# A change to a kernel

A Trainium2 kernel in raw Bass. Each change is traced through the code before it is run; then its result is given, and at the end why.

## The inputs

From the reference program:

~~~python
kernel_name = 'mk_xattn_ffn_d1_seqx_r4_04f980'
~~~

The reference program's inputs, by name, type and shape:

~~~text
x: float32 [4, 512, 512]
itok_BxS_13_99985: int32 [4, 512]
ctx_2048: float32 [4, 512, 512]
L0_ffn_weight: float32 [512, 512]
L0_ffn_bias: float32 [512]
~~~

## The kernel

This version passes the check below. Parts that the changes do not touch are left out, as marked.

~~~python
from contextlib import ExitStack
import concourse.bass as bass
from concourse import mybir
P = 128
LOG_P = 7
D = 512
KD = D // P
E = 4
VOCAB = 25000
PER_EXPERT = VOCAB // E
T = 4 * 512
NC = T // P
NT = T // P
NI = NT + E - 1
NIP = NI + 1
EPS = 1e-5
POOL_CHUNKS = 3
LAG = E + 1
LOOP_FROM, LOOP_TO = LAG + 3, NI - 3
LAST = NI + 2
def xattn_ffn(nc, x, token_ids, ctx_w, weight, bias, out):
    f32, f32r, f16, i32 = mybir.dt.float32, mybir.dt.float32r, mybir.dt.float16, mybir.dt.int32
    ALU, ACT, AX = mybir.AluOpType, mybir.ActivationFunctionType, mybir.AxisListType
    ctx = ExitStack()
    with ctx:
        def sb(name, shape, dt=f32):
            return ctx.enter_context(nc.sbuf_tensor(name, shape, dt))
        def sem(name):
            return ctx.enter_context(nc.semaphore(name))
        def bank(name):
            return ctx.enter_context(nc.psum_tensor(name, [P, D], f32))
        ps_hT, ps_z, ps_gT, ps_y = bank("ps_hT"), bank("ps_z"), bank("ps_gT"), bank("ps_y")
        ps_h2T, ps_m = bank("ps_h2T"), bank("ps_m")
# ... lines 34 to 38 left out
        half_sign = sb("half_sign", [P, KD, D], f32r)
        alpha2 = sb("alpha2", [P, D])
        bias_bc = sb("bias_bc", [P, D])
# ... lines 42 to 45 left out
        before = sb("before", [P, P], f16)
# ... lines 47 to 76 left out
        item_expert = sb("item_expert", [P, NIP], i32)
# ... lines 78 to 80 left out
        item_tile = sb("item_tile", [P, NIP], i32)
# ... lines 82 to 85 left out
        xs = sb("xs", [P, NT * D])
# ... lines 87 to 89 left out
        rs1, rs2 = sb("rs1", [P, 1]), sb("rs2", [P, 1])
        rs1_in = sb("rs1_in", [P, 1])
        nm1, nm2 = sb("nm1", [P, 1]), sb("nm2", [P, 1])
        h, h2 = sb("h", [P, D]), sb("h2", [P, D])
        hT_hi, hT_lo = sb("hT_hi", [P, D], f32r), sb("hT_lo", [P, D], f32r)
        silu, gu = sb("silu", [P, D]), sb("gu", [P, D])
        gT_hi, gT_lo = sb("gT_hi", [P, D], f32r), sb("gT_lo", [P, D], f32r)
        h2T_hi, h2T_lo = sb("h2T_hi", [P, D], f32r), sb("h2T_lo", [P, D], f32r)
        scaled = sb("scaled", [P, D])
        out_rows = [sb("out_rows0", [P, D]), sb("out_rows1", [P, D])]
        out_idx = [sb("out_idx0", [P, 1], i32), sb("out_idx1", [P, 1], i32)]
        s_bn1, s_stats1 = sem("s_bn1"), sem("s_stats1")
        s_var1, s_rs1, s_rs1_in = sem("s_var1"), sem("s_rs1"), sem("s_rs1_in")
        s_const1, s_h = sem("s_const1"), sem("s_h")
        s_hT_ps, s_hT_hi, s_hT_lo = sem("s_hT_ps"), sem("s_hT_hi"), sem("s_hT_lo")
        s_z, s_silu, s_gu = sem("s_z"), sem("s_silu"), sem("s_gu")
        s_gT_ps, s_gT_hi, s_gT_lo = sem("s_gT_ps"), sem("s_gT_hi"), sem("s_gT_lo")
        s_y, s_x1 = sem("s_y"), sem("s_x1")
        s_bn2, s_stats2 = sem("s_bn2"), sem("s_stats2")
        s_var2, s_rs2 = sem("s_var2"), sem("s_rs2")
        s_const2, s_h2 = sem("s_const2"), sem("s_h2")
        s_h2T_ps, s_h2T_hi, s_h2T_lo = sem("s_h2T_ps"), sem("s_h2T_hi"), sem("s_h2T_lo")
        s_m, s_scaled, s_xb, s_out, s_out_idx = sem("s_m"), sem("s_scaled"), sem("s_xb"), sem("s_out"), sem("s_out_idx")
        s_scattered = [sem("s_scattered0"), sem("s_scattered1")]
        EARLY = LOOP_FROM + 3
        s_rows = [sem(f"s_rows{j}") for j in range(EARLY)]
        s_rows_rest = sem("s_rows_rest")
        s_tid, s_bias = sem("s_tid"), sem("s_bias")
        s_nat = [sem(f"s_nat{w}") for w in range(E + 1)]
        s_ident, s_filled, s_masks, s_iotas = sem("s_ident"), sem("s_filled"), sem("s_masks"), sem("s_iotas")
        s_prep_ps, s_prep_hi, s_prep_lo = sem("s_prep_ps"), sem("s_prep_hi"), sem("s_prep_lo")
        s_row_abs, s_abs_bc, s_alpha_ps, s_alpha = sem("s_row_abs"), sem("s_abs_bc"), sem("s_alpha_ps"), sem("s_alpha")
        s_lane_hot, s_table = sem("s_lane_hot"), sem("s_table")
        s_waited = sem("s_waited")
        s_route = sem("s_route")
        s_chunk_ps, s_rank_ps, s_slot_ps = sem("s_chunk_ps"), sem("s_rank_ps"), sem("s_slot_ps")
        s_token_of, s_item_tile = sem("s_token_of"), sem("s_item_tile")
        s_item_expert, s_in_item = sem("s_item_expert"), sem("s_in_item")
        R = {name: n + 1 for n, name in enumerate((
            "ones", "reached0", "reached_end", "reached1", "reached2", "reached3", "onehot", "chunk_sum",
            "rank", "first_i", "slot", "last_i", "lane_i", "tile_i", "first", "lane", "tile", "first_tile",
            "end_tile", "lane_hot", "tile_hot", "touched", "tile_val", "items_of", "from0", "from1", "from2", "from3",
            "shift", "shift_step", "at_least", "item_expert_f", "shift_at", "item_shift", "item_tile_f",
            "past_end", "item_row", "row_at_least", "row_expert"))}
        WEIGHT = E
        PREPS = {0: 2, 1: 3, 3: WEIGHT}
        FIRST_HALF, SECOND_HALF = range(KD // 2), range(KD // 2, KD)
        prep_order = [(w, k) for w in (0, 1, *PREPS.values()) for k in range(KD)]
        prep_no = {wk: n for n, wk in enumerate(prep_order)}
        prep_banks = [*ps_prep, ps_z, ps_gT, ps_y, ps_m, ps_h2T, ps_prep[0]] + 3 * [*ps_prep, ps_m, ps_h2T]
        def prep_out(n, bank):
            return max((m + 1 for m in range(n) if prep_banks[m] is bank), default=0)
        def tile_of(buf, j):
            return buf[:, bass.ds(j * D, D)]
        def fixed(i):
            return isinstance(i, int)
        def has(j, n):
            return not fixed(j) or 0 <= j < n
        def at_least(eng, s, n):
            if not fixed(n) or n > 0:
                eng.wait_ge(s, n)
        def waited(eng):
            eng.sem_inc(s_waited, 1)
        def load(eng, table, j, top):
            return eng.value_load(table[0:1, bass.ds(j, 1)], min_val=0, max_val=top)
        def iterate(eng, body):
            for i in range(0, LOOP_FROM):
                body(i)
            with eng.Fori(LOOP_FROM, LOOP_TO) as i:
                body(i)
            for i in range(LOOP_TO, LAST + 1):
                body(i)
        block = ctx.enter_context(nc.Block())
        @block.sync
        def _(sp):
            sp.dma_start(tid[:], token_ids.rearrange("(p c) -> p c", p=P)).then_inc(s_tid, 16)
            for w in (0, 1, 2, 3, WEIGHT):
                if w == 3:
                    sp.wait_ge(s_rows[2], 16)
                src = weight if w == WEIGHT else ctx_w[w]
                sp.dma_start(nat[:, w], src.rearrange("(b p) d -> p b d", p=P)).then_inc(s_nat[w], 16)
            sp.dma_start(bias_bc[:], bias.partition_broadcast(P)).then_inc(s_bias, 16)
        @block.gpsimd
        def _(pool):
# ... lines 174 to 178 left out
            g.memset(minus_half[:], -0.5).then_inc(s_masks, 1)
            pool.wait_ge(s_filled, 3)
            g.affine_select(out=before[:], in_=before[:], compare_op=ALU.is_gt, fill=0.0, base=0,
                            pattern=[[1, P]], channel_multiplier=-1).then_inc(s_masks, 1)
# ... lines 183 to 190 left out
            def gather(j):
                pool.indirect_dma_start(
                    out=xs[:, j * D:(j + 1) * D], out_offset=None, in_=x,
                    in_offset=bass.IndirectOffsetOnAxis(ap=token_of[:, j:j + 1], axis=0))\
                    .then_inc(s_rows[j] if j < EARLY else s_rows_rest, 16)
            def power(j, mv, var, rs, s_stats, s_var, s_rs, s_used):
                at_least(pool, s_stats, j + 1)
                waited(pool)
                g.tensor_scalar(var[:], mv[:, 1:2], EPS, None, ALU.add).then_inc(s_var, 1)
                pool.wait_ge(s_var, j + 1)
                at_least(pool, s_used, j)
                g.tensor_tensor(rs[:], var[:], minus_half[:], ALU.pow).then_inc(s_rs, 1)
                pool.wait_ge(s_rs, j + 1)
                waited(pool)
            def constants1(j):
                power(j, mv1, var1, rs1, s_stats1, s_var1, s_rs1, s_h)
                g.tensor_tensor(rs1_in[:], rs1[:], in_item[:, bass.ds(j, 1)], ALU.mult).then_inc(s_rs1_in, 1)
                pool.wait_ge(s_rs1_in, j + 1)
                waited(pool)
                g.tensor_scalar(nm1[:], mv1[:, 0:1], rs1_in[:], -1.0, ALU.mult, ALU.mult).then_inc(s_const1, 1)
            def constants2(j):
                power(j, mv2, var2, rs2, s_stats2, s_var2, s_rs2, s_h2)
                g.tensor_scalar(nm2[:], mv2[:, 0:1], rs2[:], -1.0, ALU.mult, ALU.mult).then_inc(s_const2, 1)
            def finish(j, half):
                if not fixed(j) or j >= 2:
                    pool.wait_ge(s_scattered[half], (j - half) * 8)
                g.tensor_copy(out_idx[half][:], token_of[:, bass.ds(j, 1)]).then_inc(s_out_idx, 1)
                if not fixed(j) or j < NT - 1:
                    at_least(pool, s_scaled, j + 1)
                    at_least(pool, s_xb, j + 1)
                    g.tensor_tensor(out_rows[half][:], tile_of(xs, j), scaled[:], ALU.add).then_inc(s_out, 1)
                pool.wait_ge(s_out, j + 1)
                pool.wait_ge(s_out_idx, j + 1)
                waited(pool)
                pool.indirect_dma_start(
                    out=out, out_offset=bass.IndirectOffsetOnAxis(ap=out_idx[half][:], axis=0),
                    in_=out_rows[half][:], in_offset=None).then_inc(s_scattered[half], 16)
            pool.wait_ge(s_route, R["tile"])
            pool.wait_ge(s_iotas, 4)
            for c in range(NC - POOL_CHUNKS, NC):
                last = g.tensor_scalar(lane_hot[:, c], iota_lane[:], lane[:, c:c + 1], None, ALU.is_equal)
            last.then_inc(s_lane_hot, 1)
            pool.wait_ge(s_token_of, 1)
            for j in range(3):
                gather(j)
            pool.wait_ge(s_in_item, 1)
            constants1(0)
            gather(3)
            constants1(1)
            gather(4)
            gather(5)
            pool.wait_ge(s_bias, 16)
            def body(i, half):
                if has(i + 2, NI):
                    constants1(i + 2)
                if has(i - LAG - 1, NT):
                    finish(i - LAG - 1, half)
                if fixed(i):
                    for j in range(6 + i * 4, min(NT, 10 + i * 4)):
                        gather(j)
                if has(i - LAG + 1, NT):
                    j = i - LAG + 1
                    constants2(j)
                    at_least(pool, s_h2, j + 1)
                    waited(pool)
                    g.tensor_tensor(tile_of(xs, j), tile_of(xs, j), bias_bc[:], ALU.add).then_inc(s_xb, 1)
            for i in range(0, LOOP_FROM):
                body(i, i % 2)
            with pool.Fori(LOOP_FROM, LOOP_TO, 2) as i:
                body(i, 0)
                body(i + 1, 1)
            for i in range(LOOP_TO, LAST + 1):
                body(i, i % 2)
            for half in range(2):
                pool.wait_ge(s_scattered[half], 16 * (NT // 2))
        @block.scalar
        def _(act):
            a = nc.scalar
            def prep_hi(w, blocks=range(KD)):
                if w == WEIGHT:
                    return
                for k in blocks:
                    n = prep_no[w, k]
                    act.wait_ge(s_prep_ps, n + 1)
                    at = (w * KD + k) * D
                    a.activation(ct_hi[:, at:at + D], prep_banks[n][:], ACT.Copy).then_inc(s_prep_hi, 1)
            def norm1(j):
                tile = load(act, item_tile, j, NT - 1)
                at_least(act, s_const1, j + 1)
                at_least(act, s_hT_ps, j)
                a.activation(h[:], tile_of(xs, tile), ACT.Identity, bias=nm1[:], scale=rs1_in[:]).then_inc(s_h, 1)
            def body(i):
                if has(i, NI):
                    if fixed(i) and i == 0:
                        act.wait_ge(s_table, 1)
                    at_least(act, s_z, i + 1)
                    a.activation(silu[:], ps_z[:], ACT.Silu).then_inc(s_silu, 1)
                if has(i - LAG, NT):
                    j = i - LAG
                    at_least(act, s_h2T_ps, j + 1)
                    at_least(act, s_m, j)
                    a.activation(h2T_hi[:], ps_h2T[:], ACT.Copy).then_inc(s_h2T_hi, 1)
                if has(i + 1, NI):
                    at_least(act, s_hT_ps, i + 2)
                    a.activation(hT_hi[:], ps_hT[:], ACT.Copy).then_inc(s_hT_hi, 1)
                if fixed(i) and i in PREPS:
                    prep_hi(PREPS[i])
                if has(i + 2, NI):
                    norm1(i + 2)
                if has(i, NI):
                    at_least(act, s_gT_ps, i + 1)
                    a.activation(gT_hi[:], ps_gT[:], ACT.Copy).then_inc(s_gT_hi, 1)
                if has(i - LAG + 1, NT):
                    j = i - LAG + 1
                    at_least(act, s_const2, j + 1)
                    at_least(act, s_h2T_ps, j)
                    a.activation(h2[:], tile_of(xs, j), ACT.Identity, bias=nm2[:], scale=rs2[:]).then_inc(s_h2, 1)
                if fixed(i) and i in (1, 2):
                    act.wait_ge(s_nat[WEIGHT], 16)
                    for b in (FIRST_HALF, SECOND_HALF)[i - 1]:
                        a.activation(silu[:], nat[:, WEIGHT, b], ACT.Abs,
                                     accum_out=row_abs[:, b:b + 1]).then_inc(s_row_abs, 1)
                        act.wait_ge(s_row_abs, b + 1)
                if fixed(i) and i == LAG - 1:
                    act.wait_ge(s_alpha_ps, 1)
                    a.activation(alpha2[:], ps_prep[1][:], ACT.Copy).then_inc(s_alpha, 1)
            act.wait_ge(s_route, R["ones"])
            a.activation(silu[:, 0:1], ones[:, 0:1], ACT.Silu).then_inc(s_table, 1)
            prep_hi(0)
            prep_hi(1, range(KD - 1))
            act.wait_ge(s_item_tile, 1)
            norm1(0)
            act.wait_ge(s_hT_ps, 1)
            a.activation(hT_hi[:], ps_hT[:], ACT.Copy).then_inc(s_hT_hi, 1)
            norm1(1)
            prep_hi(1, range(KD - 1, KD))
            iterate(act, body)
        @block.vector
        def _(dve):
            v = nc.vector
            def step(name, ins):
                ins.then_inc(s_route, 1)
            def after(name):
                dve.wait_ge(s_route, R[name])
            def by_item(ap, n):
                return ap.unsqueeze(1).broadcast_to([P, n, NIP])
            def by_expert(ap, n):
                return ap.unsqueeze(2).broadcast_to([P, n, NIP])
            def over_experts(ap):
                return ap.rearrange("p e t -> p t e")
# ... lines 341 to 393 left out
            step("at_least", v.tensor_tensor(at_least_e[:], by_item(iota_item[:], E - 1),
                                             by_expert(item_from[:, 1:E], E - 1), ALU.is_ge))
# ... lines 396 to 399 left out
            step("item_shift", v.tensor_reduce(item_shift[:], over_experts(shift_at[:]), AX.X, ALU.add))
            v.tensor_copy(item_expert[:], item_expert_f[:]).then_inc(s_item_expert, 1)
            after("item_shift")
            step("item_tile_f", v.tensor_tensor(item_tile_f[:], item_shift[:], iota_item[:], ALU.add))
# ... lines 404 to 406 left out
            after("past_end")
            v.tensor_tensor(item_tile[:], item_tile_f[:], past_end[:], ALU.add).then_inc(s_item_tile, 1)
            after("item_row")
            step("row_at_least", v.tensor_tensor(row_at_least[:], by_item(item_row[:], E),
# ... lines 411 to 414 left out
            v.tensor_tensor(in_item[:], row_expert[:], item_expert_f[:], ALU.is_equal).then_inc(s_in_item, 1)
            def prep_lo(w, blocks=range(KD)):
                for k in blocks:
                    n = prep_no[w, k]
                    if w == WEIGHT:
                        dve.wait_ge(s_prep_ps, n + 1)
                        v.tensor_scalar(half_sign[:, k], prep_banks[n][:], 0.0, -0.5, ALU.is_ge, ALU.add)\
                         .then_inc(s_prep_lo, 1)
                    else:
                        dve.wait_ge(s_prep_hi, n + 1)
                        at = (w * KD + k) * D
                        v.tensor_tensor(ct_lo[:, at:at + D], prep_banks[n][:], ct_hi[:, at:at + D].bitcast(f32),
                                        ALU.subtract).then_inc(s_prep_lo, 1)
            def stats1(j, tile):
                if fixed(j) and j < EARLY:
                    dve.wait_ge(s_rows[j], 16)
                at_least(dve, s_stats1, j)
                waited(dve)
                v.bn_stats(bn1[:], tile_of(xs, tile)).then_inc(s_bn1, 1)
                dve.wait_ge(s_bn1, j + 1)
                at_least(dve, s_const1, j)
                waited(dve)
                v.bn_aggr(mv1[:], bn1[:]).then_inc(s_stats1, 1)
            def rest(lo, ps, hi, s_hi, s_lo, j):
                at_least(dve, s_hi, j + 1)
                v.tensor_tensor(lo[:], ps[:], hi[:].bitcast(f32), ALU.subtract).then_inc(s_lo, 1)
            def residual(j, tile):
                at_least(dve, s_h, min(j + E, NI) if fixed(j) else j + E)
                at_least(dve, s_x1, j)
                at_least(dve, s_y, j + 1)
                v.tensor_tensor(tile_of(xs, tile), ps_y[:], tile_of(xs, tile), ALU.add).then_inc(s_x1, 1)
            def stats2(j):
                dve.wait_ge(s_x1, j + E)
                at_least(dve, s_stats2, j)
                waited(dve)
                v.bn_stats(bn2[:], tile_of(xs, j)).then_inc(s_bn2, 1)
                dve.wait_ge(s_bn2, j + 1)
                at_least(dve, s_const2, j)
                waited(dve)
                v.bn_aggr(mv2[:], bn2[:]).then_inc(s_stats2, 1)
            def body(i):
                last_item_first = fixed(i) and i == NI
                next_tile = load(dve, item_tile, i + 3, NT - 1) if has(i + 3, NI) else None
                prev_tile = load(dve, item_tile, i - 1, NT - 1) if has(i - 1, NI) else None
                if has(i - LAG - 1, NT):
                    j = i - LAG - 1
                    if fixed(j) and j == 0:
                        dve.wait_ge(s_alpha, 1)
                    at_least(dve, s_m, j + 1)
                    at_least(dve, s_out, j)
                    v.tensor_tensor(scaled[:], ps_m[:], alpha2[:], ALU.mult).then_inc(s_scaled, 1)
                    if fixed(j) and j == NT - 1:
                        half = j % 2
                        dve.wait_ge(s_scaled, NT)
                        dve.wait_ge(s_xb, NT)
                        dve.wait_ge(s_scattered[half], 16 * (j // 2))
                        v.tensor_tensor(out_rows[half][:], tile_of(xs, j), scaled[:], ALU.add).then_inc(s_out, 1)
                if fixed(i) and i == LAG - 1:
                    for b in range(KD):
                        dve.wait_ge(s_row_abs, b + 1)
                        v.tensor_scalar(abs_bc[:, b], ones[:], row_abs[:, b:b + 1], 2.0 / D, ALU.mult, ALU.mult)\
                         .then_inc(s_abs_bc, 1)
                if has(i, NI):
                    at_least(dve, s_silu, i + 1)
                    at_least(dve, s_gT_ps, i)
                    v.tensor_tensor(gu[:], ps_z[:], silu[:], ALU.mult).then_inc(s_gu, 1)
                if last_item_first:
                    residual(i - 1, prev_tile)
                    stats2(i - LAG + 1)
                if has(i - LAG, NT):
                    rest(h2T_lo, ps_h2T, h2T_hi, s_h2T_hi, s_h2T_lo, i - LAG)
                if has(i + 1, NI):
                    rest(hT_lo, ps_hT, hT_hi, s_hT_hi, s_hT_lo, i + 1)
                if fixed(i) and i in PREPS:
                    prep_lo(PREPS[i])
                if has(i + 3, NI):
                    stats1(i + 3, next_tile)
                if has(i - 1, NI) and not last_item_first:
                    residual(i - 1, prev_tile)
                if has(i - LAG + 1, NT) and not last_item_first:
                    stats2(i - LAG + 1)
                if has(i, NI):
                    rest(gT_lo, ps_gT, gT_hi, s_gT_hi, s_gT_lo, i)
                if fixed(i) and i == LOOP_FROM - 1:
                    dve.wait_ge(s_rows_rest, 16 * (NT - EARLY))
            prep_lo(0, range(1))
            stats1(0, 0)
            prep_lo(0, range(1, KD))
            dve.wait_ge(s_item_tile, 1)
            stats1(1, load(dve, item_tile, 1, NT - 1))
            rest(hT_lo, ps_hT, hT_hi, s_hT_hi, s_hT_lo, 0)
            prep_lo(1)
            stats1(2, load(dve, item_tile, 2, NT - 1))
            iterate(dve, body)
        @block.tensor
        def _(pe):
            t = nc.tensor
            pe.wait_ge(s_masks, 5)
            pe.wait_ge(s_route, R["onehot"])
            flat = onehot[:].rearrange("p e c -> p (e c)")
            t.matmul(ps_chunk_sum, flat, ones_col[:, 0:1], start=True, stop=True).then_inc(s_chunk_ps, 1)
            t.matmul(ps_rank, before[:], flat[:, 0:E * NC], start=True, stop=False)
            pe.wait_ge(s_route, R["chunk_sum"])
            t.matmul(ps_rank, chunk_sum[:], before[:, 0:E * NC], start=False, stop=True)
            t.matmul(ps_first, chunk_sum[:], expert_before[:], start=True, stop=True).then_inc(s_rank_ps, 1)
            def transpose(ps, src):
                for b in range(KD):
                    last = t.transpose(ps[:, b * P:(b + 1) * P], src(b), ident[:])
                return last
            def prep(w, blocks=range(KD)):
                pe.wait_ge(s_nat[w], 16)
                for k in blocks:
                    n = prep_no[w, k]
                    at_least(pe, s_prep_lo, prep_out(n, prep_banks[n]))
                    transpose(prep_banks[n], lambda b: nat[:, w, b, k * P:(k + 1) * P]).then_inc(s_prep_ps, 1)
            def transpose1(j):
                at_least(pe, s_h, j + 1)
                at_least(pe, s_hT_lo, j)
                transpose(ps_hT, lambda b: h[:, b * P:(b + 1) * P]).then_inc(s_hT_ps, 1)
            def transpose2(j):
                at_least(pe, s_h2, j + 1)
                at_least(pe, s_h2T_lo, j)
                transpose(ps_h2T, lambda b: h2[:, b * P:(b + 1) * P]).then_inc(s_h2T_ps, 1)
            def product(ps, hi, lo, expert):
                for k in range(KD):
                    blk = slice(k * P, (k + 1) * P)
                    c_hi = ct_hi[:, bass.ds(expert * (KD * D) + k * D, D)]
                    c_lo = ct_lo[:, bass.ds(expert * (KD * D) + k * D, D)]
                    t.matmul(ps[:], hi[:, blk], c_hi, start=(k == 0), stop=False)
                    t.matmul(ps[:], hi[:, blk], c_lo, start=False, stop=False)
                    last = t.matmul(ps[:], lo[:, blk], c_hi, start=False, stop=(k == KD - 1))
                return last
            def product2(j, expert):
                at_least(pe, s_gT_lo, j + 1)
                at_least(pe, s_x1, j)
                product(ps_y, gT_hi, gT_lo, expert).then_inc(s_y, 1)
            def body(i):
                e_now = load(pe, item_expert, i, E - 1) if has(i, NI) else None
                e_prev = load(pe, item_expert, i - 1, E - 1) if has(i - 1, NI) else None
                last_item_first = fixed(i) and i == NI
                if has(i, NI):
                    at_least(pe, s_hT_lo, i + 1)
                    at_least(pe, s_gu, i)
                    if fixed(i) and i < E:
                        pe.wait_ge(s_prep_lo, prep_no[i, KD - 1] + 1)
                    product(ps_z, hT_hi, hT_lo, e_now).then_inc(s_z, 1)
                if last_item_first:
                    product2(i - 1, e_prev)
                if has(i - LAG, NT):
                    transpose2(i - LAG)
                if has(i + 1, NI):
                    transpose1(i + 1)
                if fixed(i) and i in PREPS:
                    prep(PREPS[i])
                if has(i - 1, NI) and not last_item_first:
                    product2(i - 1, e_prev)
                if has(i, NI):
                    at_least(pe, s_gu, i + 1)
                    at_least(pe, s_gT_lo, i)
                    transpose(ps_gT, lambda b: gu[:, b * P:(b + 1) * P]).then_inc(s_gT_ps, 1)
                if fixed(i) and i == LAG - 1:
                    pe.wait_ge(s_abs_bc, KD)
                    pe.wait_ge(s_prep_lo, prep_out(len(prep_order), ps_prep[1]))
                    for b in range(KD):
                        last = t.matmul(ps_prep[1][:, b * P:(b + 1) * P], abs_bc[:, b], ident[:], start=True, stop=True)
                    last.then_inc(s_alpha_ps, 1)
                if has(i - LAG, NT):
                    j = i - LAG
                    if fixed(j) and j == 0:
                        pe.wait_ge(s_prep_lo, len(prep_order))
                    at_least(pe, s_h2T_lo, j + 1)
                    at_least(pe, s_scaled, j)
                    for k in range(KD):
                        blk = slice(k * P, (k + 1) * P)
                        t.matmul(ps_m[:], h2T_hi[:, blk], half_sign[:, k], start=(k == 0), stop=False)
                        last = t.matmul(ps_m[:], h2T_lo[:, blk], half_sign[:, k], start=False, stop=(k == KD - 1))
                    last.then_inc(s_m, 1)
            pe.wait_ge(s_ident, 1)
            prep(0, range(KD - 1))
            pe.wait_ge(s_route, R["tile_val"])
            pe.wait_ge(s_lane_hot, 1)
            for c in range(NC):
                last = t.matmul(ps_slot, lane_hot[:, c], tile_val[:, c], start=(c == 0), stop=(c == NC - 1))
            last.then_inc(s_slot_ps, 1)
            prep(0, range(KD - 1, KD))
            prep(1, range(KD - 1))
            transpose1(0)
            prep(1, range(KD - 1, KD))
            pe.wait_ge(s_item_expert, 1)
            iterate(pe, body)
def kernel(x, itok_BxS_13_99985, ctx_2048, L0_ffn_weight, L0_ffn_bias):
    import numpy as np
    import concourse.bacc as bacc
    from concourse.bass_utils import run_bass_kernel_spmd
    given = {"x": np.ascontiguousarray(x).reshape(T, D), "token_ids": np.ascontiguousarray(itok_BxS_13_99985).reshape(T),
             "ctx_w": np.ascontiguousarray(ctx_2048), "weight": np.ascontiguousarray(L0_ffn_weight),
             "bias": np.ascontiguousarray(L0_ffn_bias)}
    nc = bacc.Bacc("TRN2", target_bir_lowering=False, num_devices=1)
    args = [nc.dram_tensor(f"in_{n}", a.shape, mybir.dt.from_np(a.dtype), kind="ExternalInput").ap()
            for n, a in given.items()]
    out = nc.dram_tensor("out_rows_dram", (T, D), mybir.dt.float32, kind="ExternalOutput").ap()
    xattn_ffn(nc, *args, out)
    r = run_bass_kernel_spmd(nc, [{f"in_{n}": a for n, a in given.items()}], core_ids=[0])
    return r.results[0]["out_rows_dram"].reshape(4, 512, D)
~~~

## The check

Each version is built for the chip and then run in the instruction-level simulator with its race detector on. The run must end, and the outputs must be finite and agree with the reference within bounds. A version can fail by a data race, a semaphore race, a deadlock, NaN or inf, wrong values, a read of memory that it has not written, or a refusal by the build. The simulator fills memory that was never written with NaN and refuses most reads of bytes that still belong to an earlier tile.

## Change 1, to the kernel above

~~~diff
--- before.py
+++ after.py
@@ -17,7 +17,7 @@
 POOL_CHUNKS = 3
 LAG = E + 1
 LOOP_FROM, LOOP_TO = LAG + 3, NI - 3
-LAST = NI + 2
+LAST_ITEM, LAST_TILE = NI - 1, NT - 1
 def xattn_ffn(nc, x, token_ids, ctx_w, weight, bias, out):
     f32, f32r, f16, i32 = mybir.dt.float32, mybir.dt.float32r, mybir.dt.float16, mybir.dt.int32
     ALU, ACT, AX = mybir.AluOpType, mybir.ActivationFunctionType, mybir.AxisListType
@@ -109,7 +109,8 @@
         s_var2, s_rs2 = sem("s_var2"), sem("s_rs2")
         s_const2, s_h2 = sem("s_const2"), sem("s_h2")
         s_h2T_ps, s_h2T_hi, s_h2T_lo = sem("s_h2T_ps"), sem("s_h2T_hi"), sem("s_h2T_lo")
-        s_m, s_scaled, s_xb, s_out, s_out_idx = sem("s_m"), sem("s_scaled"), sem("s_xb"), sem("s_out"), sem("s_out_idx")
+        s_m, s_scaled, s_out, s_out_idx = sem("s_m"), sem("s_scaled"), sem("s_out"), sem("s_out_idx")
+        s_xb, s_xb_last = sem("s_xb"), sem("s_xb_last")
         s_scattered = [sem("s_scattered0"), sem("s_scattered1")]
         EARLY = LOOP_FROM + 3
         s_rows = [sem(f"s_rows{j}") for j in range(EARLY)]
@@ -134,6 +135,7 @@
         WEIGHT = E
         PREPS = {0: 2, 1: 3, 3: WEIGHT}
         FIRST_HALF, SECOND_HALF = range(KD // 2), range(KD // 2, KD)
+        COL_HALVES = (slice(0, D // 2), slice(D // 2, D))
         prep_order = [(w, k) for w in (0, 1, *PREPS.values()) for k in range(KD)]
         prep_no = {wk: n for n, wk in enumerate(prep_order)}
         prep_banks = [*ps_prep, ps_z, ps_gT, ps_y, ps_m, ps_h2T, ps_prep[0]] + 3 * [*ps_prep, ps_m, ps_h2T]
@@ -157,7 +159,7 @@
                 body(i)
             with eng.Fori(LOOP_FROM, LOOP_TO) as i:
                 body(i)
-            for i in range(LOOP_TO, LAST + 1):
+            for i in range(LOOP_TO, LAST_ITEM):
                 body(i)
         block = ctx.enter_context(nc.Block())
         @block.sync
@@ -211,15 +213,27 @@
             def constants2(j):
                 power(j, mv2, var2, rs2, s_stats2, s_var2, s_rs2, s_h2)
                 g.tensor_scalar(nm2[:], mv2[:, 0:1], rs2[:], -1.0, ALU.mult, ALU.mult).then_inc(s_const2, 1)
+            def add_bias(j):
+                if fixed(j) and j == 0:
+                    pool.wait_ge(s_bias, 16)
+                at_least(pool, s_h2, j + 1)
+                waited(pool)
+                g.tensor_tensor(tile_of(xs, j), tile_of(xs, j), bias_bc[:], ALU.add).then_inc(s_xb, 1)
             def finish(j, half):
                 if not fixed(j) or j >= 2:
                     pool.wait_ge(s_scattered[half], (j - half) * 8)
                 g.tensor_copy(out_idx[half][:], token_of[:, bass.ds(j, 1)]).then_inc(s_out_idx, 1)
-                if not fixed(j) or j < NT - 1:
+                if not fixed(j) or j < LAST_TILE:
                     at_least(pool, s_scaled, j + 1)
-                    at_least(pool, s_xb, j + 1)
+                    if fixed(j) and j == LAST_TILE - 1:
+                        pool.wait_ge(s_xb_last, 1)
+                    else:
+                        at_least(pool, s_xb, j + 1)
                     g.tensor_tensor(out_rows[half][:], tile_of(xs, j), scaled[:], ALU.add).then_inc(s_out, 1)
-                pool.wait_ge(s_out, j + 1)
+                if fixed(j) and j == LAST_TILE:
+                    pool.wait_ge(s_out, NT + 1)
+                else:
+                    pool.wait_ge(s_out, j + 1)
                 pool.wait_ge(s_out_idx, j + 1)
                 waited(pool)
                 pool.indirect_dma_start(
@@ -239,7 +253,6 @@
             constants1(1)
             gather(4)
             gather(5)
-            pool.wait_ge(s_bias, 16)
             def body(i, half):
                 if has(i + 2, NI):
                     constants1(i + 2)
@@ -249,18 +262,21 @@
                     for j in range(6 + i * 4, min(NT, 10 + i * 4)):
                         gather(j)
                 if has(i - LAG + 1, NT):
-                    j = i - LAG + 1
-                    constants2(j)
-                    at_least(pool, s_h2, j + 1)
-                    waited(pool)
-                    g.tensor_tensor(tile_of(xs, j), tile_of(xs, j), bias_bc[:], ALU.add).then_inc(s_xb, 1)
+                    constants2(i - LAG + 1)
+                    add_bias(i - LAG + 1)
             for i in range(0, LOOP_FROM):
                 body(i, i % 2)
             with pool.Fori(LOOP_FROM, LOOP_TO, 2) as i:
                 body(i, 0)
                 body(i + 1, 1)
-            for i in range(LOOP_TO, LAST + 1):
+            for i in range(LOOP_TO, LAST_ITEM):
                 body(i, i % 2)
+            finish(LAST_TILE - 3, 0)
+            constants2(LAST_TILE - 1)
+            constants2(LAST_TILE)
+            finish(LAST_TILE - 2, 1)
+            finish(LAST_TILE - 1, 0)
+            finish(LAST_TILE, 1)
             for half in range(2):
                 pool.wait_ge(s_scattered[half], 16 * (NT // 2))
         @block.scalar
@@ -279,17 +295,27 @@
                 at_least(act, s_const1, j + 1)
                 at_least(act, s_hT_ps, j)
                 a.activation(h[:], tile_of(xs, tile), ACT.Identity, bias=nm1[:], scale=rs1_in[:]).then_inc(s_h, 1)
+            def make_silu(i):
+                if fixed(i) and i == 0:
+                    act.wait_ge(s_table, 1)
+                at_least(act, s_z, i + 1)
+                a.activation(silu[:], ps_z[:], ACT.Silu).then_inc(s_silu, 1)
+            def make_gT_hi(i, hi):
+                at_least(act, s_gT_ps, i + 1)
+                a.activation(hi[:], ps_gT[:], ACT.Copy).then_inc(s_gT_hi, 1)
+            def make_h2T_hi(j):
+                at_least(act, s_h2T_ps, j + 1)
+                at_least(act, s_m, j)
+                a.activation(h2T_hi[:], ps_h2T[:], ACT.Copy).then_inc(s_h2T_hi, 1)
+            def norm2(j):
+                at_least(act, s_const2, j + 1)
+                at_least(act, s_h2T_ps, j)
+                a.activation(h2[:], tile_of(xs, j), ACT.Identity, bias=nm2[:], scale=rs2[:]).then_inc(s_h2, 1)
             def body(i):
                 if has(i, NI):
-                    if fixed(i) and i == 0:
-                        act.wait_ge(s_table, 1)
-                    at_least(act, s_z, i + 1)
-                    a.activation(silu[:], ps_z[:], ACT.Silu).then_inc(s_silu, 1)
+                    make_silu(i)
                 if has(i - LAG, NT):
-                    j = i - LAG
-                    at_least(act, s_h2T_ps, j + 1)
-                    at_least(act, s_m, j)
-                    a.activation(h2T_hi[:], ps_h2T[:], ACT.Copy).then_inc(s_h2T_hi, 1)
+                    make_h2T_hi(i - LAG)
                 if has(i + 1, NI):
                     at_least(act, s_hT_ps, i + 2)
                     a.activation(hT_hi[:], ps_hT[:], ACT.Copy).then_inc(s_hT_hi, 1)
@@ -298,13 +324,9 @@
                 if has(i + 2, NI):
                     norm1(i + 2)
                 if has(i, NI):
-                    at_least(act, s_gT_ps, i + 1)
-                    a.activation(gT_hi[:], ps_gT[:], ACT.Copy).then_inc(s_gT_hi, 1)
+                    make_gT_hi(i, gT_hi)
                 if has(i - LAG + 1, NT):
-                    j = i - LAG + 1
-                    at_least(act, s_const2, j + 1)
-                    at_least(act, s_h2T_ps, j)
-                    a.activation(h2[:], tile_of(xs, j), ACT.Identity, bias=nm2[:], scale=rs2[:]).then_inc(s_h2, 1)
+                    norm2(i - LAG + 1)
                 if fixed(i) and i in (1, 2):
                     act.wait_ge(s_nat[WEIGHT], 16)
                     for b in (FIRST_HALF, SECOND_HALF)[i - 1]:
@@ -325,6 +347,15 @@
             norm1(1)
             prep_hi(1, range(KD - 1, KD))
             iterate(act, body)
+            make_silu(LAST_ITEM)
+            make_h2T_hi(LAST_TILE - 2)
+            make_gT_hi(LAST_ITEM, hT_hi)
+            norm2(LAST_TILE - 1)
+            make_h2T_hi(LAST_TILE - 1)
+            norm2(LAST_TILE)
+            act.wait_ge(s_h2T_ps, NT)
+            act.wait_ge(s_y, LAST_ITEM)
+            a.activation(gT_hi[:], ps_h2T[:], ACT.Copy).then_inc(s_h2T_hi, 1)
         @block.vector
         def _(dve):
             v = nc.vector
@@ -452,35 +483,32 @@
                 at_least(dve, s_const2, j)
                 waited(dve)
                 v.bn_aggr(mv2[:], bn2[:]).then_inc(s_stats2, 1)
+            def scale(j):
+                if fixed(j) and j == 0:
+                    dve.wait_ge(s_alpha, 1)
+                at_least(dve, s_m, j + 1)
+                at_least(dve, s_out, j)
+                v.tensor_tensor(scaled[:], ps_m[:], alpha2[:], ALU.mult).then_inc(s_scaled, 1)
+            def gate(i):
+                at_least(dve, s_silu, i + 1)
+                at_least(dve, s_gT_ps, i)
+                v.tensor_tensor(gu[:], ps_z[:], silu[:], ALU.mult).then_inc(s_gu, 1)
+            def add_bias(j):
+                dve.wait_ge(s_bias, 16)
+                dve.wait_ge(s_h2, j + 1)
+                v.tensor_tensor(tile_of(xs, j), tile_of(xs, j), bias_bc[:], ALU.add).then_inc(s_xb_last, 1)
             def body(i):
-                last_item_first = fixed(i) and i == NI
                 next_tile = load(dve, item_tile, i + 3, NT - 1) if has(i + 3, NI) else None
                 prev_tile = load(dve, item_tile, i - 1, NT - 1) if has(i - 1, NI) else None
                 if has(i - LAG - 1, NT):
-                    j = i - LAG - 1
-                    if fixed(j) and j == 0:
-                        dve.wait_ge(s_alpha, 1)
-                    at_least(dve, s_m, j + 1)
-                    at_least(dve, s_out, j)
-                    v.tensor_tensor(scaled[:], ps_m[:], alpha2[:], ALU.mult).then_inc(s_scaled, 1)
-                    if fixed(j) and j == NT - 1:
-                        half = j % 2
-                        dve.wait_ge(s_scaled, NT)
-                        dve.wait_ge(s_xb, NT)
-                        dve.wait_ge(s_scattered[half], 16 * (j // 2))
-                        v.tensor_tensor(out_rows[half][:], tile_of(xs, j), scaled[:], ALU.add).then_inc(s_out, 1)
+                    scale(i - LAG - 1)
                 if fixed(i) and i == LAG - 1:
                     for b in range(KD):
                         dve.wait_ge(s_row_abs, b + 1)
                         v.tensor_scalar(abs_bc[:, b], ones[:], row_abs[:, b:b + 1], 2.0 / D, ALU.mult, ALU.mult)\
                          .then_inc(s_abs_bc, 1)
                 if has(i, NI):
-                    at_least(dve, s_silu, i + 1)
-                    at_least(dve, s_gT_ps, i)
-                    v.tensor_tensor(gu[:], ps_z[:], silu[:], ALU.mult).then_inc(s_gu, 1)
-                if last_item_first:
-                    residual(i - 1, prev_tile)
-                    stats2(i - LAG + 1)
+                    gate(i)
                 if has(i - LAG, NT):
                     rest(h2T_lo, ps_h2T, h2T_hi, s_h2T_hi, s_h2T_lo, i - LAG)
                 if has(i + 1, NI):
@@ -489,9 +517,9 @@
                     prep_lo(PREPS[i])
                 if has(i + 3, NI):
                     stats1(i + 3, next_tile)
-                if has(i - 1, NI) and not last_item_first:
+                if has(i - 1, NI):
                     residual(i - 1, prev_tile)
-                if has(i - LAG + 1, NT) and not last_item_first:
+                if has(i - LAG + 1, NT):
                     stats2(i - LAG + 1)
                 if has(i, NI):
                     rest(gT_lo, ps_gT, gT_hi, s_gT_hi, s_gT_lo, i)
@@ -506,6 +534,30 @@
             prep_lo(1)
             stats1(2, load(dve, item_tile, 2, NT - 1))
             iterate(dve, body)
+            tile_17, tile_18 = (load(dve, item_tile, j, NT - 1) for j in (LAST_ITEM - 1, LAST_ITEM))
+            gate(LAST_ITEM)
+            scale(LAST_TILE - 3)
+            rest(h2T_lo, ps_h2T, h2T_hi, s_h2T_hi, s_h2T_lo, LAST_TILE - 2)
+            rest(hT_lo, ps_gT, hT_hi, s_gT_hi, s_gT_lo, LAST_ITEM)
+            residual(LAST_ITEM - 1, tile_17)
+            stats2(LAST_TILE - 1)
+            residual(LAST_ITEM, tile_18)
+            stats2(LAST_TILE)
+            scale(LAST_TILE - 2)
+            rest(h2T_lo, ps_h2T, h2T_hi, s_h2T_hi, s_h2T_lo, LAST_TILE - 1)
+            add_bias(LAST_TILE - 1)
+            add_bias(LAST_TILE)
+            rest(gT_lo, ps_h2T, gT_hi, s_h2T_hi, s_h2T_lo, LAST_TILE)
+            scale(LAST_TILE - 1)
+            half = LAST_TILE % 2
+            dve.wait_ge(s_xb_last, 2)
+            dve.wait_ge(s_scattered[half], 16 * (LAST_TILE // 2))
+            for n, cols in enumerate(COL_HALVES):
+                dve.wait_ge(s_m, NT + n)
+                v.tensor_tensor(gu[:, cols], ps_z[:, cols], alpha2[:, cols], ALU.mult).then_inc(s_scaled, 1)
+                dve.wait_ge(s_scaled, NT + n)
+                v.tensor_tensor(out_rows[half][:, cols], xs[:, LAST_TILE * D:][:, cols], gu[:, cols], ALU.add)\
+                 .then_inc(s_out, 1)
         @block.tensor
         def _(pe):
             t = nc.tensor
@@ -544,51 +596,56 @@
                     t.matmul(ps[:], hi[:, blk], c_lo, start=False, stop=False)
                     last = t.matmul(ps[:], lo[:, blk], c_hi, start=False, stop=(k == KD - 1))
                 return last
-            def product2(j, expert):
+            def product1(i, expert):
+                at_least(pe, s_hT_lo, i + 1)
+                at_least(pe, s_gu, i)
+                if fixed(i) and i < E:
+                    pe.wait_ge(s_prep_lo, prep_no[i, KD - 1] + 1)
+                product(ps_z, hT_hi, hT_lo, expert).then_inc(s_z, 1)
+            def transpose_g(i):
+                at_least(pe, s_gu, i + 1)
+                at_least(pe, s_gT_lo, i)
+                transpose(ps_gT, lambda b: gu[:, b * P:(b + 1) * P]).then_inc(s_gT_ps, 1)
+            def product2(j, expert, hi=gT_hi, lo=gT_lo):
                 at_least(pe, s_gT_lo, j + 1)
                 at_least(pe, s_x1, j)
-                product(ps_y, gT_hi, gT_lo, expert).then_inc(s_y, 1)
+                product(ps_y, hi, lo, expert).then_inc(s_y, 1)
+            def product3(ps, hi, lo, blocks=range(KD), cols=slice(0, D)):
+                for k in blocks:
+                    blk = slice(k * P, (k + 1) * P)
+                    sign = half_sign[:, k, cols]
+                    t.matmul(ps[:, cols], hi[:, blk], sign, start=(k == 0), stop=False)
+                    last = t.matmul(ps[:, cols], lo[:, blk], sign, start=False, stop=(k == KD - 1))
+                return last
+            def start_product3(j):
+                if fixed(j) and j == 0:
+                    pe.wait_ge(s_prep_lo, len(prep_order))
+                at_least(pe, s_h2T_lo, j + 1)
+                at_least(pe, s_scaled, j)
             def body(i):
                 e_now = load(pe, item_expert, i, E - 1) if has(i, NI) else None
                 e_prev = load(pe, item_expert, i - 1, E - 1) if has(i - 1, NI) else None
-                last_item_first = fixed(i) and i == NI
                 if has(i, NI):
-                    at_least(pe, s_hT_lo, i + 1)
-                    at_least(pe, s_gu, i)
-                    if fixed(i) and i < E:
-                        pe.wait_ge(s_prep_lo, prep_no[i, KD - 1] + 1)
-                    product(ps_z, hT_hi, hT_lo, e_now).then_inc(s_z, 1)
-                if last_item_first:
-                    product2(i - 1, e_prev)
+                    product1(i, e_now)
                 if has(i - LAG, NT):
                     transpose2(i - LAG)
                 if has(i + 1, NI):
                     transpose1(i + 1)
                 if fixed(i) and i in PREPS:
                     prep(PREPS[i])
-                if has(i - 1, NI) and not last_item_first:
+                if has(i - 1, NI):
                     product2(i - 1, e_prev)
                 if has(i, NI):
-                    at_least(pe, s_gu, i + 1)
-                    at_least(pe, s_gT_lo, i)
-                    transpose(ps_gT, lambda b: gu[:, b * P:(b + 1) * P]).then_inc(s_gT_ps, 1)
+                    transpose_g(i)
                 if fixed(i) and i == LAG - 1:
                     pe.wait_ge(s_abs_bc, KD)
                     pe.wait_ge(s_prep_lo, prep_out(len(prep_order), ps_prep[1]))
                     for b in range(KD):
                         last = t.matmul(ps_prep[1][:, b * P:(b + 1) * P], abs_bc[:, b], ident[:], start=True, stop=True)
                     last.then_inc(s_alpha_ps, 1)
-                if has(i - LAG, NT):
-                    j = i - LAG
-                    if fixed(j) and j == 0:
-                        pe.wait_ge(s_prep_lo, len(prep_order))
-                    at_least(pe, s_h2T_lo, j + 1)
-                    at_least(pe, s_scaled, j)
-                    for k in range(KD):
-                        blk = slice(k * P, (k + 1) * P)
-                        t.matmul(ps_m[:], h2T_hi[:, blk], half_sign[:, k], start=(k == 0), stop=False)
-                        last = t.matmul(ps_m[:], h2T_lo[:, blk], half_sign[:, k], start=False, stop=(k == KD - 1))
-                    last.then_inc(s_m, 1)
+                if has(i - LAG, NT) and not (fixed(i) and i == LAST_ITEM - 1):
+                    start_product3(i - LAG)
+                    product3(ps_m, h2T_hi, h2T_lo).then_inc(s_m, 1)
             pe.wait_ge(s_ident, 1)
             prep(0, range(KD - 1))
             pe.wait_ge(s_route, R["tile_val"])
@@ -602,6 +659,24 @@
             prep(1, range(KD - 1, KD))
             pe.wait_ge(s_item_expert, 1)
             iterate(pe, body)
+            e_17, e_18 = (load(pe, item_expert, j, E - 1) for j in (LAST_ITEM - 1, LAST_ITEM))
+            product1(LAST_ITEM, e_18)
+            transpose2(LAST_TILE - 2)
+            start_product3(LAST_TILE - 3)
+            product3(ps_m, h2T_hi, h2T_lo).then_inc(s_m, 1)
+            transpose_g(LAST_ITEM)
+            product2(LAST_ITEM - 1, e_17)
+            product2(LAST_ITEM, e_18, hT_hi, hT_lo)
+            start_product3(LAST_TILE - 2)
+            product3(ps_m, h2T_hi, h2T_lo).then_inc(s_m, 1)
+            transpose2(LAST_TILE - 1)
+            start_product3(LAST_TILE - 1)
+            product3(ps_m, h2T_hi, h2T_lo, FIRST_HALF)
+            transpose2(LAST_TILE)
+            product3(ps_m, h2T_hi, h2T_lo, SECOND_HALF).then_inc(s_m, 1)
+            pe.wait_ge(s_h2T_lo, NT)
+            for cols in COL_HALVES:
+                product3(ps_z, gT_hi, gT_lo, cols=cols).then_inc(s_m, 1)
 def kernel(x, itok_BxS_13_99985, ctx_2048, L0_ffn_weight, L0_ffn_bias):
     import numpy as np
     import concourse.bacc as bacc
~~~

### Trace

**Step 1. Hunks in order.**
- `LAST` becomes `LAST_ITEM = 18`, `LAST_TILE = 15` (NT = 16, NI = 19, LAG = 5, loop 8..16). `iterate` now ends after body(17).
- New semaphore `s_xb_last`; new `COL_HALVES`, columns 0:256 and 256:512.
- Pool: `add_bias` takes over the `s_bias` wait. `finish` changes its `s_xb` and `s_out` waits. A tail runs finish(12), constants2(14), constants2(15), finish(13), finish(14), finish(15).
- ACT: helpers; the tail puts item 18's gT_hi in `hT_hi` and tile 15's h2T_hi in `gT_hi`.
- DVE: helpers; the tail reuses `hT_lo`, `gT_lo` and `gu`, adds the bias to tiles 14 and 15, and finishes tile 15 in two column halves.
- PE: helpers; body(17) skips product3(12). The tail splits product3(14) around transpose2(15) and puts tile 15's product in `ps_z`.

**Step 2. Do the tail counts continue from body(17)?**
- PE body(17) runs product1(17), transpose2(12), transpose1(18), product2(16), transpose_g(17). The tail adds product1(18), transpose2(13), product3(12).
- `start_product3(12)` needs `s_h2T_lo` 13 and `s_scaled` 12; DVE body(17) supplies both through rest(12) and scale(11).
- `make_h2T_hi(13)` waits for `s_m` 13, which is product3(12), so h2T_hi is not overwritten early.

These counts meet.

**Step 3. Is the reuse of hT_hi and hT_lo safe?**
- `make_gT_hi(LAST_ITEM, hT_hi)` waits for `s_gT_ps` 19. Transpose_g(18) waited for `s_gu` 19, which follows `s_silu` 19 and `s_z` 19, so product1(18) has read both buffers.
- DVE's `rest(hT_lo, ps_gT, hT_hi, ...)` waits for `s_gT_hi` 19, and product2(18) waits for `s_gT_lo` 19. The writers precede the read under the new names.

**Step 4. Is the reuse of gT_hi and gT_lo safe?** Product2(17) is their last old reader and raises `s_y` to 18. ACT has `act.wait_ge(s_y, LAST_ITEM)`, with LAST_ITEM = 18. DVE's gT_lo write waits for `s_h2T_hi` 16, which follows that. Closed by that ACT wait.

**Step 5. Can the tail deadlock?**
- DVE gate(18), scale(12), rest(13), rest(gT 18): `s_m` 13 comes before transpose_g on PE, and gate(18) has already given `s_gu` 19.
- Residual(17) needs `s_y` 18; product2(18) needs `s_x1` 18; residual(18) needs `s_y` 19. These alternate.
- Stats2(15) needs `s_const2` 15 from Pool's constants2(14), which stands after finish(12). Finish(12) needs `s_scaled` 13, already given.
- Constants2(15) needs `s_h2` 15; norm2(14) needs `s_const2` 15 and `s_h2T_ps` 14.
- Scale(13) needs `s_m` 14 and `s_out` 13, which finish(12) supplies.
- Product3(14) needs `s_h2T_lo` 15 and `s_scaled` 14; transpose2(15) needs `s_h2` 16, from norm2(15).
- Scale(14) needs `s_m` 15 and `s_out` 14, from finish(13).

No cycle appears.

**Step 6. Bias moves.**
- Pool's `s_bias` wait sits in add_bias(0), a fixed trip at i = 4. Pool's `s_xb` reaches 14 (tiles 0..13), and finish(13) asks for 14.
- DVE's add_bias(14) waits for `s_bias` and `s_h2` 15; tile 15 waits for 16. Norm2 has then read each tile, and norm2 follows residual and bn_stats through `s_const2`.
- Finish(14) waits for `s_xb_last` 1. Both increments come from DVE, strict FIFO by the Trainium skill's tensor engine page, and the first is tile 14's.

The moved bias holds.

**Step 7. Operands of the last tile.** Each DVE operation has one PSUM input at most: `ps_z` with `alpha2`, then `xs` with `gu`. `half_sign[:, k, cols]` is a 256-column moving operand and the output stays in one bank. `s_m` is 15 after tile 14, then 16 and 17, matching `NT + n`. `s_scaled` is 15 after scale(14), then 16 and 17. Legal, and the counts agree.

**Step 8. Two halves in one bank.** PE raises `s_m` to 16 after `ps_z[:, 0:256]` and goes on to 256:512. DVE waits only for `s_m` 16 before reading 0:256. The bytes are disjoint, and the second half's start clears bits, not data (the Trainium skill's PSUM page). That page also says a TensorE write and a VectorE read of one bank and quadrant collide even at disjoint columns. Does anything order the second product against DVE's first read? Nothing does. This is a possible bank conflict. It occurs in time only if DVE is not held longer by `dve.wait_ge(s_scattered[half], 112)`, tile 13's scatter.

**Step 9. Who may raise `s_out`?**
- Pool raises it once per tile for j = 0..14, giving 15. DVE raises it twice for tile 15, giving 17.
- Finish(14) issues its add with `.then_inc(s_out, 1)`, then `pool.wait_ge(s_out, j + 1)`, that is 15, then scatters `out_rows[0]`.
- The removed block reached DVE's increment through the old `at_least(dve, s_out, j)` with j = 15, so DVE's increment came after Pool's fifteenth. The new last-tile code does not call `scale(15)`. Which wait replaces it?
- `s_xb_last` 2 is DVE's own. `s_scattered[1]` 112 is seven scatters, tiles 1..13, so it proves only finish(13), `s_out` 14. `s_m` 16 and 17 come from PE, whose last products wait only for `s_h2T_lo` 16. `s_scaled` 16 and 17 are DVE's own. The last explicit `s_out` wait is scale(14)'s, for 14.
- Pool's add for tile 14 and DVE's first-half add are therefore unordered. With `s_out` at 14, DVE's first increment can make it 15 while Pool's add is still writing `out_rows[0]`, and Pool's wait for 15 then passes. The scatter can read unfinished rows.

Pool's in-order issue does not help: the wait is there because issue is not completion. Nothing closes this question.

**Step 10. The remaining wait.** Finish(15) waits for `s_out` 17, the total of all increments, so it is sound. DVE's overwrite of `out_rows[1]` follows tile 13's scatter, and `gu`'s old reader transpose_g(18) is long past. The buffer `scaled` is safe because the last tile uses `gu`.

**Step 11. Weighing.** Two unordered spots stand: the shared `ps_z` bank and finish(14)'s wait for `s_out` 15. Neither need bite on every timing. The semaphore fault is explicit: two engines increment one semaphore without order, and a wait can be met by the wrong one. The bank conflict depends on the detector treating disjoint columns of one bank as a conflict. The forecast is a semaphore race on `s_out`, with the bank conflict as the second candidate.

Verdict before the run: it fails with a semaphore race (chance of passing: 9 in 100).

### Result

The version failed with a data race.

~~~text
PsumBankConflict: PSUM bank conflict (core 0): DVE READ(ps_z) and the earlier PE WRITE(ps_z) both use PSUM bank 1, partitions 0-31, and nothing orders them: the earlier instruction is PE instruction #912 and engine DVE is only synchronized with PE instructions through #904.
Prior Instruction I-3592 :  PE Matmult out=[dt.float32@ps_z_set+256:[[512, 128], [1, 256]]] in=[dt.float32r@half_sign_set+1792:[[2048, 128], [1, 256]], dt.float32r@gT_lo_set+384:[[512, 128], [1, 128]]] start_tensor_calc=False stop_tensor_calc=True tile_size=(128, 128) tile_position=(0, 0)  update:S[s_m]++1
Current Instruction I-1853 : DVE TensorTensor wait:S[s_m]>=16 out=[dt.float32@gu_set:[[512, 128], [1, 256]]] in=[dt.float32@ps_z_set:[[512, 128], [1, 256]], dt.float32@alpha2_set:[[512, 128], [1, 256]]] op=AluOpType.mult  update:S[s_scaled]++1
~~~

## Trying a fix

Step 8 found this conflict: DVE is synchronized through PE #904, the eighth matmul of the first half, while #912, the eighth of the second, still uses `ps_z`, bank 1. A separate bank keeps both halves overlapping; `ps_hT` is free after `s_hT_lo` 19. Step 9's `s_out` race needs a DVE wait for 15.

~~~diff
--- before.py
+++ after.py
@@ -552,8 +552,9 @@
             half = LAST_TILE % 2
             dve.wait_ge(s_xb_last, 2)
+            dve.wait_ge(s_out, LAST_TILE)
             dve.wait_ge(s_scattered[half], 16 * (LAST_TILE // 2))
             for n, cols in enumerate(COL_HALVES):
                 dve.wait_ge(s_m, NT + n)
-                v.tensor_tensor(gu[:, cols], ps_z[:, cols], alpha2[:, cols], ALU.mult).then_inc(s_scaled, 1)
+                v.tensor_tensor(gu[:, cols], (ps_z, ps_hT)[n][:, cols], alpha2[:, cols], ALU.mult).then_inc(s_scaled, 1)
                 dve.wait_ge(s_scaled, NT + n)
                 v.tensor_tensor(out_rows[half][:, cols], xs[:, LAST_TILE * D:][:, cols], gu[:, cols], ALU.add)\
@@ -676,6 +677,6 @@
             product3(ps_m, h2T_hi, h2T_lo, SECOND_HALF).then_inc(s_m, 1)
             pe.wait_ge(s_h2T_lo, NT)
-            for cols in COL_HALVES:
-                product3(ps_z, gT_hi, gT_lo, cols=cols).then_inc(s_m, 1)
+            for ps, cols in zip((ps_z, ps_hT), COL_HALVES):
+                product3(ps, gT_hi, gT_lo, cols=cols).then_inc(s_m, 1)
 def kernel(x, itok_BxS_13_99985, ctx_2048, L0_ffn_weight, L0_ffn_bias):
     import numpy as np
~~~

DVE reads `ps_z` while PE writes only `ps_hT`, whose last readers precede product1(18). The new wait puts both DVE increments of `s_out` after Pool's fifteenth; Pool reaches that one from scale(14) and the first `s_xb_last` increment, both already issued, so no cycle arises. Counts stay 17 on `s_m`, `s_scaled` and `s_out`. The remaining risk is a fault elsewhere in the tail that the first stop hid. Chance of passing: 88 in 100.

The patched version passed the check.

The run confirms that the patched version passes with the second half in `ps_hT` and the new wait in place; it was not run on a chip. The patch cures both unordered spots, but no run tested the bank move or the new wait alone. It gives up some overlap: `dve.wait_ge(s_out, LAST_TILE)` also holds the first multiply for Pool's tile 14 add, although only the add that raises `s_out` needs it.

## Why change 1 failed

The bank rule comes from the Trainium skill's PSUM page: TensorE and VectorE may not access one bank and quadrant at once, disjoint columns included. Before the change tile 15 had one product in `ps_m` and one `s_m` increment after its last matmul, so DVE's read found PE finished with the bank.

The second rule concerns `s_out`. An increment that a wait for at least a count did not count is safe when it is ordered after the wait or after the counted increments. DVE's increments for tile 15 had neither order against Pool's wait for 15 in finish(14). Before the change `at_least(dve, s_out, j)` with j = 15 gave it.

A chip would be harmed whenever the two bank accesses overlap: that page measured `PSUM_COLLISION` and wrong reads for a TensorE write against a VectorE read. How often the two overlap in this kernel was not measured.

The trace in hindsight. Step 8 found the exact pair and cited the deciding rule; step 11 then ranked it second. It called the conflict dependent on "the detector treating disjoint columns of one bank as a conflict", although step 8 had already cited the page on disjoint columns. Step 8 also weighed the `s_scattered[half]` delay, but the message objects to missing order, and a delay from Pool orders nothing against PE.

On DVE the `ps_z[:, cols]` multiply stands before the add that raises `s_out`, and the message calls the PE write the earlier access, so in this run the bank conflict was met first.

Step 9's second fault stands by the code but was not run to a report. The patched version does not have it: DVE waits for `s_out` 15, all of Pool's increments, before it adds its own two.

To carry over. When one PSUM result is split into column halves that are signalled separately, check that the producer's next half goes to another bank than the one the reader drains, or that a wait orders the two accesses; disjoint columns do not separate them. When two unordered faults are found, compare where their instructions stand on the shared engine; the earlier one is met first if the other side of its pair has run by then.
